# Attention stage of layer 1: softmax normalisation moved from the Vector engine to GpSimd, with two output-sum buffers

A Trainium2 kernel in raw Bass, reviewed for correctness before it was run.

## The reference

~~~python
import numpy as np
import jax
import jax.numpy as jnp
def _softmax(x, axis=-1):
    return jax.nn.softmax(x, axis=axis)
def _gelu(x):
    return jax.nn.gelu(x, approximate=True)
def _silu(x):
    return jax.nn.silu(x)
def _sigmoid(x):
    return jax.nn.sigmoid(x)
def _layernorm(x, axis=-1, eps=1e-05):
    m = jnp.mean(x, axis=axis, keepdims=True)
    v = jnp.var(x, axis=axis, keepdims=True)
    return (x - m) / jnp.sqrt(v + eps)
def _scatter_add(tgt, idx, src, axis=0):
    return tgt.at[idx].add(src)
def _segment_sum(src, seg, n):
    return jax.ops.segment_sum(src, seg, n)
kernel_name = 'mk_seq_postln_d2_jaxref_r8_0aea3e'
def setup_inputs(seed: int=0):
    np.random.seed(seed)
    _w = jnp.asarray
    def _L0_attn_setup():
        import jax, jax.numpy as jnp
        import numpy as np
        N_HEADS = 16
        SCALE = 8.0
        key = jax.random.key(seed)
        k1, k2, k3, k4 = jax.random.split(key, 4)
        b, n, d_model, inner = (8, 256, 128, 128)
        x = jax.random.normal(k1, (b, n, d_model), dtype=jnp.float32)
        Wqkv = jax.random.normal(k2, (3 * inner, d_model), dtype=jnp.float32) * (1.0 / np.sqrt(d_model))
        Wproj = jax.random.normal(k3, (d_model, inner), dtype=jnp.float32) * (1.0 / np.sqrt(inner))
        bproj = jax.random.normal(k4, (d_model,), dtype=jnp.float32) * 0.01
        return {'x': x, 'Wqkv': Wqkv, 'Wproj': Wproj, 'bproj': bproj}
    _L0_attn_in = _L0_attn_setup()
    def _L0_ffn_setup():
        import jax, jax.numpy as jnp
        import numpy as np
        B, S, D, O, E, K = (4, 256, 128, 128, 8, 2)
        key = jax.random.key(seed)
        ks = jax.random.split(key, 5)
        scale_in = 1.0 / np.sqrt(D)
        x = jax.random.normal(ks[0], (B, S, D), dtype=jnp.float32)
        gate_w = jax.random.uniform(ks[1], (E, D), jnp.float32, -scale_in, scale_in)
        gate_b = jax.random.uniform(ks[2], (E,), jnp.float32, -scale_in, scale_in)
        expert_w = jax.random.uniform(ks[3], (E, D, O), jnp.float32, -scale_in, scale_in)
        expert_b = jax.random.uniform(ks[4], (E, O), jnp.float32, -scale_in, scale_in)
        return {'x': x, 'gate_w': gate_w, 'gate_b': gate_b, 'expert_w': expert_w, 'expert_b': expert_b}
    _L0_ffn_in = _L0_ffn_setup()
    def _L1_attn_setup():
        import jax, jax.numpy as jnp
        import numpy as np
        D = 128
        H = 16
        DH = D // H
        B, N = (4, 128)
        key = jax.random.key(seed)
        k0, k1, k2 = jax.random.split(key, 3)
        x = jax.random.normal(k0, (B, N, D), jnp.float32)
        Wkqv = jax.random.normal(k1, (H, D, 2 * D + DH), jnp.float32) * 0.02
        bkqv = jnp.zeros((H, 2 * D + DH), jnp.float32)
        Wp = jax.random.normal(k2, (D, D), jnp.float32) * 0.02
        bp = jnp.zeros((D,), jnp.float32)
        return {'x': x, 'Wkqv': Wkqv, 'bkqv': bkqv, 'Wp': Wp, 'bp': bp}
    _L1_attn_in = _L1_attn_setup()
    def _L1_ffn_setup():
        import jax, jax.numpy as jnp
        import numpy as np
        E = 8
        K = 2
        D = 128
        H = 342
        B, S = (2, 256)
        def _moe_forward(x, centroid, Wg, bg, W1, b1, W2, b2):
            T = x.shape[0] * x.shape[1]
            xs = x.reshape(T, D)
            d2 = jnp.sum(xs * xs, axis=-1, keepdims=True) + jnp.sum(centroid * centroid, axis=-1)[None, :] - 2.0 * (xs @ centroid.T)
            dist = jnp.sqrt(jnp.maximum(d2, 1e-12))
            w, sel = jax.lax.top_k(dist, K)
            w = jax.nn.softmax(w.astype(jnp.float32), axis=1).astype(x.dtype)
            we = jnp.zeros((T, E), dtype=x.dtype).at[jnp.arange(T)[:, None], sel].add(w)
            out = jnp.zeros_like(xs)
            for e in range(E):
                h = jax.nn.silu(xs @ Wg[e] + bg[e]) * (xs @ W1[e] + b1[e])
                out = out + we[:, e:e + 1] * (h @ W2[e] + b2[e])
            return out.reshape(x.shape)
        key = jax.random.key(seed)
        ks = jax.random.split(key, 9)
        scale = 0.02
        return {'x': jax.random.normal(ks[0], (B, S, D), dtype=jnp.float32), 'centroid': jax.random.normal(ks[1], (E, D), dtype=jnp.float32), 'Wg': jax.random.normal(ks[2], (E, D, H), dtype=jnp.float32) * scale, 'bg': jnp.zeros((E, H), dtype=jnp.float32), 'W1': jax.random.normal(ks[3], (E, D, H), dtype=jnp.float32) * scale, 'b1': jnp.zeros((E, H), dtype=jnp.float32), 'W2': jax.random.normal(ks[4], (E, H, D), dtype=jnp.float32) * scale, 'b2': jnp.zeros((E, D), dtype=jnp.float32)}
    _L1_ffn_in = _L1_ffn_setup()
    _d = {'L0_attn_x': _L0_attn_in['x'], 'L0_attn_Wqkv': _L0_attn_in['Wqkv'], 'L0_attn_Wproj': _L0_attn_in['Wproj'], 'L0_attn_bproj': _L0_attn_in['bproj'], 'L0_ffn_gate_w': _L0_ffn_in['gate_w'], 'L0_ffn_gate_b': _L0_ffn_in['gate_b'], 'L0_ffn_expert_w': _L0_ffn_in['expert_w'], 'L0_ffn_expert_b': _L0_ffn_in['expert_b'], 'L1_attn_Wkqv': _L1_attn_in['Wkqv'], 'L1_attn_bkqv': _L1_attn_in['bkqv'], 'L1_attn_Wp': _L1_attn_in['Wp'], 'L1_attn_bp': _L1_attn_in['bp'], 'L1_ffn_centroid': _L1_ffn_in['centroid'], 'L1_ffn_Wg': _L1_ffn_in['Wg'], 'L1_ffn_bg': _L1_ffn_in['bg'], 'L1_ffn_W1': _L1_ffn_in['W1'], 'L1_ffn_b1': _L1_ffn_in['b1'], 'L1_ffn_W2': _L1_ffn_in['W2'], 'L1_ffn_b2': _L1_ffn_in['b2']}
    _x0 = _d['L0_attn_x']
    _d['L0_attn_x'] = jax.random.normal(jax.random.fold_in(jax.random.key(seed), 1), (16, 512, 128), dtype=_x0.dtype)
    del _x0
    return _d
def reference(L0_attn_x, L0_attn_Wqkv, L0_attn_Wproj, L0_attn_bproj, L0_ffn_gate_w, L0_ffn_gate_b, L0_ffn_expert_w, L0_ffn_expert_b, L1_attn_Wkqv, L1_attn_bkqv, L1_attn_Wp, L1_attn_bp, L1_ffn_centroid, L1_ffn_Wg, L1_ffn_bg, L1_ffn_W1, L1_ffn_b1, L1_ffn_W2, L1_ffn_b2):
    def _L0_attn_ref(x, Wqkv, Wproj, bproj):
        import jax, jax.numpy as jnp
        import numpy as np
        N_HEADS = 16
        SCALE = 8.0
        b, n, _ = x.shape
        qkv = jnp.einsum('bnm,fm->bnf', x, Wqkv)
        qkv = qkv.reshape(b, n, N_HEADS, -1)
        dh = qkv.shape[3] // 3
        q, k, v = (qkv[..., :dh], qkv[..., dh:2 * dh], qkv[..., 2 * dh:])
        scores = jnp.einsum('bnhd,bngd->bnhg', q, k) / SCALE
        attn = jax.nn.softmax(scores, axis=-1)
        out = jnp.einsum('bnhg,bngd->bnhd', attn, v)
        out = out.reshape(b, n, -1)
        return jnp.einsum('bni,mi->bnm', out, Wproj) + bproj
    def _L0_ffn_ref(x, gate_w, gate_b, expert_w, expert_b):
        import jax, jax.numpy as jnp
        import numpy as np
        B, S, D, O, E, K = (4, 256, 128, 128, 8, 2)
        logits = jnp.einsum('bsd,ed->bse', x, gate_w) + gate_b
        if K < E:
            topv, topi = jax.lax.top_k(logits, K)
            keep = jax.nn.one_hot(topi, E, dtype=jnp.float32).sum(axis=-2)
            logits = jnp.where(keep > 0, logits, -jnp.inf)
        gate_score = jax.nn.softmax(logits, axis=-1)
        expert_out = jnp.einsum('bsd,edo->bseo', x, expert_w) + expert_b
        out = jnp.einsum('bseo,bse->bso', expert_out, gate_score)
        return out
    def _L1_attn_ref(x, Wkqv, bkqv, Wp, bp):
        import jax, jax.numpy as jnp
        import numpy as np
        D = 128
        H = 16
        DH = D // H
        B, N = (4, 128)
        Bm, Nm, Dm = x.shape
        y = jnp.einsum('bnd,hde->bhne', x, Wkqv) + bkqv[None, :, None, :]
        k = y[..., :Dm]
        q = y[..., Dm:2 * Dm]
        v = y[..., 2 * Dm:]
        A = jnp.einsum('bhnd,bhmd->bhnm', q, k) / jnp.sqrt(jnp.float32(Dm))
        mask = jnp.tril(jnp.ones((Nm, Nm), dtype=bool))
        A = jnp.where(mask[None, None], A, -jnp.inf)
        A = jax.nn.softmax(A, axis=-1)
        sa = jnp.einsum('bhnm,bhmd->bnhd', A, v).reshape(Bm, Nm, Dm)
        return sa @ Wp + bp
    def _L1_ffn_ref(x, centroid, Wg, bg, W1, b1, W2, b2):
        import jax, jax.numpy as jnp
        import numpy as np
        E = 8
        K = 2
        D = 128
        H = 342
        B, S = (2, 256)
        def _moe_forward(x, centroid, Wg, bg, W1, b1, W2, b2):
            T = x.shape[0] * x.shape[1]
            xs = x.reshape(T, D)
            d2 = jnp.sum(xs * xs, axis=-1, keepdims=True) + jnp.sum(centroid * centroid, axis=-1)[None, :] - 2.0 * (xs @ centroid.T)
            dist = jnp.sqrt(jnp.maximum(d2, 1e-12))
            w, sel = jax.lax.top_k(dist, K)
            w = jax.nn.softmax(w.astype(jnp.float32), axis=1).astype(x.dtype)
            we = jnp.zeros((T, E), dtype=x.dtype).at[jnp.arange(T)[:, None], sel].add(w)
            out = jnp.zeros_like(xs)
            for e in range(E):
                h = jax.nn.silu(xs @ Wg[e] + bg[e]) * (xs @ W1[e] + b1[e])
                out = out + we[:, e:e + 1] * (h @ W2[e] + b2[e])
            return out.reshape(x.shape)
        return _moe_forward(x, centroid, Wg, bg, W1, b1, W2, b2)
    x = L0_attn_x
    x = _layernorm(x + _L0_attn_ref(x, L0_attn_Wqkv, L0_attn_Wproj, L0_attn_bproj), axis=-1)
    x = _layernorm(x + _L0_ffn_ref(x, L0_ffn_gate_w, L0_ffn_gate_b, L0_ffn_expert_w, L0_ffn_expert_b), axis=-1)
    x = _layernorm(x + _L1_attn_ref(x, L1_attn_Wkqv, L1_attn_bkqv, L1_attn_Wp, L1_attn_bp), axis=-1)
    x = _layernorm(x + _L1_ffn_ref(x, L1_ffn_centroid, L1_ffn_Wg, L1_ffn_bg, L1_ffn_W1, L1_ffn_b1, L1_ffn_W2, L1_ffn_b2), axis=-1)
    return x
_drawn_inputs = setup_inputs
def setup_inputs(seed=0):
    import zlib
    import numpy as np
    out = dict(_drawn_inputs(seed))
    spreads = {'L1_attn_bkqv': (0.0, 0.372),
     'L1_attn_bp': (0.0, 0.1),
     'L1_ffn_bg': (0.0, 0.8),
     'L1_ffn_b1': (0.0, 0.8),
     'L1_ffn_b2': (0.0, 0.447)}
    factors = {'L1_attn_Wkqv': 8.0,
     'L1_attn_Wp': 2.737,
     'L1_ffn_Wg': 7.464,
     'L1_ffn_W1': 7.396,
     'L1_ffn_W2': 6.721}
    for name, (base, spread) in spreads.items():
        noise = np.random.default_rng([zlib.crc32(name.encode()), seed]).standard_normal(out[name].shape)
        drawn = base * np.exp(spread * noise) if base else spread * noise
        out[name] = jnp.asarray(drawn.astype(out[name].dtype))
    for name, factor in factors.items():
        out[name] = (out[name] * factor).astype(out[name].dtype)
    return out
~~~

## The kernel before

This version passed the check below.

Parts that the change does not touch are left out, as marked.

~~~python
from contextlib import ExitStack
import concourse.bass as bass
from concourse import mybir
ALU = mybir.AluOpType
ACT = mybir.ActivationFunctionType
F32 = mybir.dt.float32
BF16 = mybir.dt.bfloat16
F16 = mybir.dt.float16
U32 = mybir.dt.uint32
I32 = mybir.dt.int32
AX_X = mybir.AxisListType.X
P = 128
H = 16
DH = P // H
E = 8
EPS = 1e-5
MASKED = -1e30
def when(eng, semaphore, count):
    if not isinstance(count, int) or count > 0:
        eng.wait_ge(semaphore, count)
def wait_alone(eng, semaphore, count, passed):
    eng.wait_ge(semaphore, count)
# ... lines 23 to 34 left out
def layer0(nc, sh, xT_in, wqkv, wproj, bproj, gate_w, gate_b, expert_w, expert_b, wv1, keep):
    x_all, xT_all, v_all, ident, ones = keep
    NP = sh.tiles // 2
    HH = H * H
    sems = []
    with ExitStack() as ctx:
        def sb(name, shape, dt=F32):
            return ctx.enter_context(nc.sbuf_tensor(name, shape, dt))
        def pb(name):
            return ctx.enter_context(nc.psum_tensor(name, [P, 4 * P], F32))
        def sem(name):
            sems.append(nc.alloc_semaphore(name))
# ... lines 47 to 122 left out
        NWEIGHTS = 8
        GATE_STEPS = 8
# ... lines 125 to 140 left out
        with nc.Block() as block:
# ... lines 142 to 178 left out
            def _(pool):
# ... lines 180 to 190 left out
                def by_head(t):
                    return t[:, :].rearrange("p (h g) -> p h g", g=H)
                def normalise(u, j):
                    s = 2 * u + j
                    pool.wait_ge(recips_ready, s + 1)
                    when(pool, pv_multiplied, 2 * s)
                    pool.tensor_tensor(by_head(probs), by_head(exps),
                                       exp_rec[:, :].unsqueeze(2).to_broadcast([P, 2 * H, H]),
                                       ALU.mult).then_inc(probs_ready, 1)
                def pv_products(u, j, a):
                    s = 2 * u + j
                    pool.wait_ge(probs_ready, s + 1)
                    when(pool, pv_summed, 2 * (s - 1) + a + 1)
                    pool.tensor_tensor(
# ... lines 205 to 207 left out
                        kv[j][:, (2 * a + 1) * P:(2 * a + 2) * P].rearrange("p (g d) -> p g d", d=DH)
                        .unsqueeze(2).to_broadcast([P, H, H, DH]), ALU.mult).then_inc(pv_multiplied, 1)
                def pairs(t):
                    return t[:, :].rearrange("p (a c) -> p a c", c=2)
                def inverse1(u, j):
# ... lines 213 to 219 left out
                    pool.wait_ge(var1_ready, 2 * s + 1)
                    pool.tensor_tensor(rstd1[:, :], var1[:, :], minus_half[:, :], ALU.pow).then_inc(rstd1_made, 1)
                    pool.wait_ge(rstd1_made, s + 1)
                    pool.wait_ge(var1_ready, 2 * (s + 1))
                    pool.tensor_tensor(shift1[:, :], mean1[:, :], rstd1[:, :], ALU.mult).then_inc(shift1_ready, 1)
                def inverse2(u, j):
                    s = 2 * u + j
                    wait_alone(pool, moments2, 2 * (s + 1), pool_passed)
                    when(pool, x2_ready, 2 * s)
                    pool.tensor_tensor(var2[:, :], pairs(mv2)[:, :, 1], eps_pair[:, :], ALU.add)\
                        .then_inc(var2_ready, 1)
                    pool.tensor_scalar(mean2[:, :], pairs(mv2)[:, :, 0], -1.0, 0.0, ALU.mult, ALU.add)\
                        .then_inc(var2_ready, 1)
                    pool.wait_ge(var2_ready, 2 * s + 1)
                    pool.tensor_tensor(rstd2[:, :], var2[:, :], minus_half[:, :], ALU.pow).then_inc(rstd2_made, 1)
                    pool.wait_ge(rstd2_made, s + 1)
                    pool.wait_ge(var2_ready, 2 * (s + 1))
                    pool.tensor_tensor(shift2[:, :], mean2[:, :], rstd2[:, :], ALU.mult).then_inc(shift2_ready, 1)
                def step(u, j, part):
                    if part[2]:
                        normalise(*before(u, j, 1))
                    if part[3]:
                        inverse1(*before(u, j, 2))
# ... lines 243 to 372 left out
            def _(act):
# ... lines 374 to 409 left out
                def apply_gates(u, j, a, half):
# ... lines 411 to 414 left out
                    for e in range(4 * half, 4 * half + 4):
                        last = act.activation(tile(gated[a], e), tile(ps_y[half], e % 4), ACT.Copy,
                                              scale=gates[:, a * E + e:a * E + e + 1])
                    last.then_inc(gated_ready, 1)
                def copy_gT(u, j):
                    s = 2 * u + j
# ... lines 421 to 442 left out
                def copy_v(u, j):
                    s = 2 * u + j
                    act.wait_ge(v_ps, s + 1)
                    for a in range(2):
                        act.copy(v_heads[:, bass.ds(u, 1), :, 2 * j + a:2 * j + a + 1, 0:DH]
                                 .rearrange("p b h k c -> p (b h k) c"),
                                 tile(ps_v, a).rearrange("p (h c) -> p h c", h=H)).then_inc(v_sb, 1)
# ... lines 450 to 483 left out
            def _(dve):
# ... lines 485 to 509 left out
                def qk_products(u, j, a):
# ... lines 511 to 513 left out
                    dve.tensor_tensor(
                        tile(qk_prod, a, HH * DH).rearrange("p (h g d) -> p h g d", h=H, g=H),
                        ps_qkv[a][:, 0:P].rearrange("p (h d) -> p h d", h=H).unsqueeze(2)
                        .to_broadcast([P, H, H, DH]),
                        kv[j][:, 2 * a * P:(2 * a + 1) * P].rearrange("p (g d) -> p g d", g=H)
                        .unsqueeze(1).to_broadcast([P, H, H, DH]), ALU.mult).then_inc(qk_multiplied, 1)
                def gate(u, j):
                    s = 2 * u + j
# ... lines 522 to 538 left out
                    dve.tensor_tensor(picked[:, :].rearrange("p (a e r) -> p a e r", a=2, r=2),
                                      iota[:, :].rearrange("p (a e r) -> p a e r", a=2, r=2),
                                      index.unsqueeze(2).to_broadcast(by_rank), ALU.is_equal).then_inc(gate_step, 1)
                    dve.wait_ge(gate_step, base + 4)
                    weights = ps_gw.rearrange("p (a r) -> p a r", r=2)
                    dve.reciprocal(weights[:, :, 0], ps_gden).then_inc(gate_step, 1)
                    dve.wait_ge(gate_step, base + 6)
                    dve.tensor_tensor(weights[:, :, 1], gexp[:, :], weights[:, :, 0], ALU.mult).then_inc(gate_step, 1)
                    dve.wait_ge(gate_step, base + 7)
                    dve.tensor_tensor(weighted[:, :].rearrange("p (a e r) -> p a e r", a=2, r=2),
                                      picked[:, :].rearrange("p (a e r) -> p a e r", a=2, r=2),
                                      weights.unsqueeze(2).to_broadcast(by_rank), ALU.mult).then_inc(gate_step, 1)
                    dve.wait_ge(gate_step, base + 8)
                    when(dve, gT_ps, s)
# ... lines 553 to 557 left out
                def qk_sums(u, j):
                    s = 2 * u + j
                    dve.wait_ge(qk_multiplied, 2 * (s + 1))
                    when(dve, scores_shifted, 2 * s)
                    dve.tensor_reduce(ps_scores[:, :], by_head(qk_prod[:, :], DH), AX_X, ALU.add)\
                       .then_inc(scores_summed, 1)
                def find_max(u, j):
# ... lines 565 to 567 left out
                def shift_scores(u, j):
# ... lines 569 to 571 left out
                    for a in range(2):
                        dve.tensor_tensor(by_head(tile(shifted, a, HH)), by_head(tile(ps_scores, a, HH)),
                                          tile(score_max, a, H).unsqueeze(2).to_broadcast([P, H, H]),
                                          ALU.subtract).then_inc(scores_shifted, 1)
                def exp_sums(u, j):
                    s = 2 * u + j
                    when(dve, recips_ready, s)
                    for a in range(2):
                        dve.wait_ge(exps_ready, 2 * s + a + 1)
                        dve.tensor_reduce(tile(exp_sum, a, H), by_head(tile(exps, a, HH)), AX_X, ALU.add)\
                           .then_inc(exps_summed, 1)
                def exp_recips(u, j):
                    s = 2 * u + j
                    dve.wait_ge(exps_summed, 2 * (s + 1))
                    when(dve, probs_ready, s)
                    dve.reciprocal(exp_rec[:, :], exp_sum[:, :]).then_inc(recips_ready, 1)
                def step(u, j, part):
                    if part[3]:
# ... lines 590 to 600 left out
                        shift_scores(u, j)
                        exp_sums(u, j)
                        exp_recips(u, j)
                steps(dve, step)
    nc.clear_and_free_semaphores(sems)
    nc.all_engine_barrier()
def attention1(nc, sh, wqT, wkT, bq, keep, sa_all):
    xT_all, v_all, ident = keep
    S, B = sh.seq, sh.blocks
    NK = sh.batches * H
    PV = DH + 1
    PARTS = 3
    RAISE = 2.0 ** 15
    SCALE = float(P) ** -0.5
    with ExitStack() as ctx:
        def sb(name, shape, dt=F32):
            return ctx.enter_context(nc.sbuf_tensor(name, shape, dt))
        def sem(name):
            return ctx.enter_context(nc.semaphore(name))
        wq = sb("wq_sb", [P, H * P])
        wk = sb("wk_sb", [P, H * P])
        bq_sb = sb("bq_sb", [P, H])
        m_all = sb("m_all", [P, H * P])
        mb_all = sb("mb_all", [P, H])
        m_head = [sb(f"m_head{j}", [P, P]) for j in range(2)]
        mask = sb("mask", [P, S])
        qm = [sb(f"qm{j}", [P, S]) for j in range(2)]
        neg_max = sb("neg_max", [P, B])
        probs = [sb(f"p{i}", [P, (i + 1) * P]) for i in range(B)]
        groups = ((3,), (2, 0), (1,))
        width = [sum(i + 1 for i in group) * P for group in groups]
        group_of = {3: (0, 0), 2: (1, 0), 0: (1, 3 * P), 1: (2, 0)}
        leadT = [sb(f"leadT{g}", [P, n], F16) for g, n in enumerate(width)]
        restT = [sb(f"restT{g}", [P, n], F16) for g, n in enumerate(width)]
        v_parts = [sb(f"v_parts{j}", [P, B * PARTS * PV], BF16) for j in range(2)]
        v_rest = sb("v_rest", [P, B * PV])
        out_sum, recip = sb("out_sum", [P, B * PV]), sb("recip", [P, B])
        ps_low, ps_s2, ps_s3, ps_t0, ps_t1 = (
            ctx.enter_context(nc.psum_tensor(name, [P, S], F32)) for name in ("ps_low", "ps_s2", "ps_s3", "ps_t0", "ps_t1"))
        ps_s = (ps_low[:, 2 * P:3 * P], ps_low[:, 0:2 * P], ps_s2[:, 0:3 * P], ps_s3[:, :])
        ps_t = (ps_t0, ps_t1, ps_t0)
        ps_m = (ps_low, ps_s2, ps_s3, ps_t0)
        ps_qm = ctx.enter_context(nc.psum_tensor("ps_qm", [P, S], F32))
        ps_o = ctx.enter_context(nc.psum_tensor("ps_o", [P, S], F32))
        out_ps = ps_o[:, 0:B * PARTS * PV].rearrange("p (i n) -> p i n", n=PARTS * PV)
        weights_in = sem("b_weights_in")
        consts_zeroed, consts_made = sem("b_consts_zeroed"), sem("b_consts_made")
        m_ps, m_sb = sem("m_ps"), sem("m_sb")
        mb_ps, mb_sb = sem("mb_ps"), sem("mb_sb")
        m_head_ready = sem("m_head_ready")
        qm_ps, qm_sb = sem("qm_ps"), sem("qm_sb")
        scores_ps = {i: sem(f"scores_ps{i}") for i in (1, 2, 3)}
        max_ready = [sem(f"max_ready{i}") for i in range(B)]
        probs_ready = [sem(f"probs_ready{i}") for i in range(B)]
        pT_ps = [sem(f"pT_ps{g}") for g in range(3)]
        lead_ready = [sem(f"lead_ready{g}") for g in range(3)]
        rest_ready = [sem(f"rest_ready{g}") for g in range(3)]
        v_rest_step, v_parts_ready, out_summed = sem("v_rest_step"), sem("v_parts_ready"), sem("out_summed")
        passed, passed_dve = sem("b_passed"), sem("b_passed_dve")
        out_ready_ps = sem("out_ready_ps")
        recips_ready, out_ready = sem("b_recips_ready"), sem("out_ready")
        def steps(step):
            def one(k):
                step(k // 2, k % 2, k + 1 < NK, k >= 1, k < NK)
            def run(eng):
                for k in range(4):
                    one(k)
                with eng.Fori(1, NK // 4 - 1) as v:
                    for j in range(4):
                        step(2 * v + j // 2, j % 2, True, True, True)
                for k in range(NK - 4, NK + 1):
                    one(k)
            return run
        def before(u, j, k):
            return u + (j - k) // 2, (j - k) % 2
        sa_steps = sa_all[:, :].rearrange("p (k i c) -> p k i c", i=B, c=DH)
        def sequence(u):
            return u // (H // 2)
        with nc.Block() as block:
            @block.sync
            def _(sp):
                sp.dma_start(wq[:, :], wqT).then_inc(weights_in, 16)
                sp.dma_start(wk[:, :], wkT).then_inc(weights_in, 16)
                sp.dma_start(bq_sb[:, :], bq).then_inc(weights_in, 16)
            @block.gpsimd
            def _(pool):
                pool.memset(mask[:, :], 0.0).then_inc(consts_zeroed, 1)
                pool.wait_ge(consts_zeroed, 1)
                pool.affine_select(out=mask[:, 3 * P:4 * P], in_=mask[:, 3 * P:4 * P], compare_op=ALU.is_ge,
                                   fill=MASKED, base=0, pattern=[[-1, P]], channel_multiplier=1)\
                    .then_inc(consts_made, 1)
                pool.wait_ge(m_sb, H // 4)
                def load_head(u, j):
                    k = 2 * u + j
                    when(pool, qm_ps, k - 1)
                    pool.tensor_copy(m_head[j][:, :], m_all[:, bass.ds((k % H) * P, P)])\
                        .then_inc(m_head_ready, 1)
                def split_values(u, j):
                    k = 2 * u + j
                    parts = v_parts[j][:, :].rearrange("p (i s c) -> p i s c", s=PARTS, c=PV)
                    rest = v_rest[:, :].rearrange("p (i c) -> p i c", c=PV)
                    values = v_all[:, bass.ds(k * B * PV, B * PV)].rearrange("p (i c) -> p i c", c=PV)
                    when(pool, out_ready_ps, k - 1)
                    pool.sem_inc(passed, 1)
                    pool.tensor_copy(parts[:, :, 0, :], values).then_inc(v_parts_ready, 1)
                    wait_alone(pool, v_parts_ready, 3 * k + 1, passed)
                    pool.tensor_tensor(rest, values, parts[:, :, 0, :], ALU.subtract).then_inc(v_rest_step, 1)
                    wait_alone(pool, v_rest_step, k + 1, passed)
                    pool.tensor_copy(parts[:, :, 1, :], rest).then_inc(v_parts_ready, 1)
                    pool.wait_ge(v_parts_ready, 3 * k + 2)
                    pool.tensor_tensor(parts[:, :, 2, :], rest, parts[:, :, 1, :], ALU.subtract)\
                        .then_inc(v_parts_ready, 1)
                def step(u, j, nxt, last, this):
                    if nxt:
                        load_head(*before(u, j, -1))
                        split_values(*before(u, j, -1))
                load_head(0, 0)
                split_values(0, 0)
                steps(step)(pool)
            @block.tensor
            def _(pe):
                pe.wait_ge(weights_in, 48)
                for g in range(H // 4):
                    for h in range(4 * g, 4 * g + 4):
                        mm = pe.matmul(ps_m[g][:, (h % 4) * P:(h % 4 + 1) * P], wq[:, h * P:(h + 1) * P],
                                       wk[:, h * P:(h + 1) * P], start=True, stop=True)
                    mm.then_inc(m_ps, 1)
                for h in range(H):
                    mm = pe.matmul(ps_qm[:, h:h + 1], wk[:, h * P:(h + 1) * P], bq_sb[:, h:h + 1],
                                   start=True, stop=True)
                mm.then_inc(mb_ps, 1)
                pe.wait_ge(m_sb, H // 4)
                pe.wait_ge(mb_sb, 1)
                def queries(u, j):
                    k = 2 * u + j
                    pe.wait_ge(m_head_ready, k + 1)
                    when(pe, qm_sb, k)
                    pe.matmul(ps_qm[:, :], m_head[j][:, :], xT_all[:, bass.ds(sequence(u) * S, S)],
                              start=True, stop=True).then_inc(qm_ps, 1)
                def scores(u, j, i):
                    k = 2 * u + j
                    pe.wait_ge(qm_sb, k + 1)
                    for n in ((1, 0) if i == 1 else (i,)):
                        when(pe, probs_ready[n], k)
                        mm = pe.matmul(ps_s[n], qm[j][:, n * P:(n + 1) * P],
                                       xT_all[:, bass.ds(sequence(u) * S, (n + 1) * P)], start=True, stop=True)
                    mm.then_inc(scores_ps[i], 1)
                def turn(u, j, g):
                    k = 2 * u + j
                    if g == 0:
                        when(pe, rest_ready[2], k)
                    if g == 1:
                        when(pe, rest_ready[1], k)
# ... lines 754 to 762 left out
                def weighted_values(u, j):
                    k = 2 * u + j
                    pe.wait_ge(v_parts_ready, 3 * (k + 1))
                    when(pe, out_summed, k)
                    for i in (3, 2, 0, 1):
                        g, at = group_of[i]
                        pe.wait_ge(rest_ready[g], k + 1)
                        for n in range(i + 1):
                            for part in (leadT[g], restT[g]):
                                mm = pe.matmul(out_ps[:, i, :], part[:, at + n * P:at + (n + 1) * P],
                                               v_parts[j][:, n * PARTS * PV:(n + 1) * PARTS * PV],
                                               start=(n == 0 and part is leadT[g]), stop=(n == i and part is restT[g]))
                    mm.then_inc(out_ready_ps, 1)
                def step(u, j, nxt, last, this):
                    b = before(u, j, 1)
                    if last:
                        turn(*b, 0)
                    if this:
                        scores(u, j, 3)
                    if last:
                        turn(*b, 1)
                    if this:
                        scores(u, j, 2)
                    if last:
                        turn(*b, 2)
                    if nxt:
                        queries(*before(u, j, -1))
                    if this:
                        scores(u, j, 1)
                    if last:
                        weighted_values(*b)
                queries(0, 0)
                steps(step)(pe)
            @block.scalar
            def _(act):
# ... lines 798 to 817 left out
                def copy_lead(u, j, g):
# ... lines 819 to 821 left out
                    act.activation(leadT[g][:, :], ps_t[g][:, 0:width[g]], ACT.Copy, scale=RAISE)\
                       .then_inc(lead_ready[g], 1)
                def step(u, j, nxt, last, this):
                    b = before(u, j, 1)
                    if last:
                        copy_lead(*b, 0)
                        copy_lead(*b, 1)
                    if this:
                        exponentials(u, j, 3)
                    if last:
                        copy_lead(*b, 2)
                    if this:
                        exponentials(u, j, 2)
                    if nxt:
                        copy_queries(*before(u, j, -1))
                    if this:
                        exponentials(u, j, 1)
                        exponentials(u, j, 0)
                copy_queries(0, 0)
                steps(step)(act)
            @block.vector
            def _(dve):
                dve.wait_ge(consts_made, 1)
                def mask_and_max(u, j, i):
                    k = 2 * u + j
                    n = (i + 1) * P
                    wait_alone(dve, scores_ps[max(i, 1)], k + 1, passed_dve)
                    dve.tensor_tensor_reduce(out=ps_s[i], in0=ps_s[i], in1=mask[:, S - n:S],
                                             scale=-1.0, scalar=3e38, op0=ALU.add, op1=ALU.min,
                                             accum_out=neg_max[:, i:i + 1]).then_inc(max_ready[i], 1)
                def take_rest(u, j, g):
                    k = 2 * u + j
                    dve.wait_ge(lead_ready[g], k + 1)
                    when(dve, out_ready_ps, k)
                    dve.scalar_tensor_tensor(out=restT[g][:, :], in0=ps_t[g][:, 0:width[g]], scalar=RAISE,
                                             in1=leadT[g][:, :], op0=ALU.mult, op1=ALU.subtract)\
                       .then_inc(rest_ready[g], 1)
                def normalise(u, j):
                    k = 2 * u + j
                    sums = out_sum[:, :].rearrange("p (i c) -> p i c", c=PV)
                    dve.wait_ge(out_ready_ps, k + 1)
                    when(dve, out_ready, k)
                    dve.tensor_reduce(sums, out_ps.rearrange("p i (s c) -> p i c s", s=PARTS), AX_X, ALU.add)\
                       .then_inc(out_summed, 1)
                    dve.wait_ge(out_summed, k + 1)
                    dve.reciprocal(recip[:, :], sums[:, :, DH]).then_inc(recips_ready, 1)
                    dve.wait_ge(recips_ready, k + 1)
                    dve.tensor_tensor(sa_steps[:, bass.ds(k, 1), :, :].rearrange("p k i c -> p (k i) c"),
                                      sums[:, :, 0:DH], recip[:, :].unsqueeze(2).to_broadcast([P, B, DH]),
                                      ALU.mult).then_inc(out_ready, 1)
                def step(u, j, nxt, last, this):
                    b = before(u, j, 1)
                    if last:
                        take_rest(*b, 0)
                    if this:
                        mask_and_max(u, j, 3)
                    if last:
                        take_rest(*b, 1)
                    if this:
                        mask_and_max(u, j, 2)
                    if last:
                        take_rest(*b, 2)
                    if this:
                        mask_and_max(u, j, 1)
                        mask_and_max(u, j, 0)
                    if last:
                        normalise(*b)
                steps(step)(dve)
def skewed(eng, n, begin, ahead, depth, stride, step):
    def one(s):
        step(s // stride, s % stride, lambda p: 0 <= s - p < n)
    whole = (n - ahead - begin) // stride * stride
    for s in range(begin):
        one(s)
    first, j0 = begin // stride, begin % stride
    with eng.Fori(first, first + whole // stride) as u:
        for j in range(j0, j0 + stride):
            step(u + j // stride, j % stride, lambda p: True)
    for s in range(begin + whole, n + depth):
        one(s)
def earlier(u, j, p, stride=2):
    return u + (j - p) // stride, (j - p) % stride
ROW = P + 1
NOWHERE = 1 << 22
def route1(nc, sh, wp, bp, bv1, cT, keep, sa_all, routing, expert_loads):
    x_all, ident, ones = keep
    rows_dram, squares_all, tile_expert, tile_row = routing
    B, S = sh.blocks, sh.seq
    NG, NT, LIST, TILES = sh.batches, sh.tiles, sh.list_rows, sh.listed_tiles
    with ExitStack() as ctx:
        def sb(name, shape, dt=F32):
            return ctx.enter_context(nc.sbuf_tensor(name, shape, dt))
        def sem(name):
            return ctx.enter_context(nc.semaphore(name))
        wp_sb, bp_sb = sb("wp_sb", [P, P]), sb("bp_sb", [1, P])
        bv_sb, bias = sb("bv_sb", [P, 1]), sb("r_bias", [1, P])
        cT_sb, cT2, csq_in, csq = sb("cT_sb", [P, E]), sb("cT2", [P, E]), sb("csq_in", [P, E]), sb("csq", [1, E])
        ones_col = sb("ones_col", [P, 1])
        iota = sb("r_iota", [P, B * E])
        list_base = sb("list_base", [P, E])
        place_in_tile = sb("place_in_tile", [P, 1])
        minus_half = sb("r_minus_half", [P, B])
        before16, ones16 = sb("before16", [P, P], BF16), sb("ones16", [P, P], BF16)
# ... lines 925 to 945 left out
        def pb(name):
            return ctx.enter_context(nc.psum_tensor(name, [P, S], F32))
# ... lines 948 to 964 left out
        NORM = 2 * B + 2
        PICK = 2 * B + 4
        PLACE = 4
# ... lines 968 to 971 left out
        def by_tile(t, n):
            return t[:, :].rearrange("p (i c) -> p i c", c=n)
        sa_groups = sa_all[:, :].rearrange("p (g h i c) -> p g h i c", h=H, i=B, c=DH)
        with nc.Block() as block:
            @block.sync
# ... lines 977 to 998 left out
            def _(pool):
# ... lines 1000 to 1016 left out
                pool.wait_ge(consts_made, 1)
                pool.tensor_scalar(list_base[:, :], iota[:, 0:E], float(LIST), 0.0, ALU.mult, ALU.add)\
                    .then_inc(consts_made, 1)
                pool.wait_ge(consts_made, 9)
                def inverse3(u, j):
                    g = 2 * u + j
                    pool.wait_ge(norm3_step, NORM * (g + 1))
                    pool.tensor_tensor(rstd3[:, :], var3[:, :], minus_half[:, :], ALU.pow).then_inc(rstd3_ready, 1)
                def scatter(u, j):
                    g = 2 * u + j
# ... lines 1027 to 1111 left out
            def _(act):
                act.wait_ge(consts_made, 9)
                def copy_sa(u, j):
                    g = 2 * u + j
                    when(act, saT_ps, g)
                    act.copy(sa_tile[:, :].rearrange("p (i h c) -> p h i c", h=H, c=DH),
                             sa_groups[:, bass.ds(g, 1), :, :, :].rearrange("p g h i c -> p (g h) i c"))\
                       .then_inc(sa_copied, 1)
# ... lines 1120 to 1159 left out
            def _(dve):
                dve.wait_ge(weights_in, 64)
                dve.wait_ge(consts_made, 9)
                dve.tensor_scalar(cT2[:, :], cT_sb[:, :], -2.0, None, ALU.mult).then_inc(c_squared, 1)
                dve.tensor_tensor(csq_in[:, :], cT_sb[:, :], cT_sb[:, :], ALU.mult).then_inc(c_squared, 1)
                dve.tensor_copy(base[:, :], list_base[:, :]).then_inc(c_ready, 1)
                dve.wait_ge(csq_ps, 1)
# ... lines 1167 to 1184 left out
                def norm3(u, j):
# ... lines 1186 to 1190 left out
                    for i in range(B):
                        dve.tensor_scalar(blk(x3[j], i), blk(r3, i), mv3[:, 2 * i:2 * i + 1], rstd3[:, i:i + 1],
                                          ALU.subtract, ALU.mult).then_inc(x3_ready, 1)
                def square_distances(u, j):
                    g = 2 * u + j
# ... lines 1196 to 1201 left out
                def pick(u, j):
# ... lines 1203 to 1218 left out
                    for r in range(2):
                        dve.tensor_tensor(by_tile(picked[r][j], E), by_tile(iota, E),
                                          idxs[:, :, r:r + 1].to_broadcast([P, B, E]), ALU.is_equal)\
                           .then_inc(pick_step, 1)
                    dve.wait_ge(pick_step, base_count + 2 * B + 4)
# ... lines 1224 to 1226 left out
                def find_places(u, j):
# ... lines 1228 to 1231 left out
                    dve.tensor_tensor(by_tile(place, E), ps_place[:, 0:B * E].rearrange("p (i c) -> p i c", c=E),
                                      base[:, :].unsqueeze(1).to_broadcast([P, B, E]), ALU.add)\
                       .then_inc(place_step, 1)
                    dve.wait_ge(place_step, count + 1)
                    dve.tensor_tensor(base[:, :], base[:, :], ps_place[:, B * E:(B + 1) * E], ALU.add)\
                       .then_inc(place_step, 1)
                    for r in range(2):
                        when(dve, slot_step, 4 * g + 2 * r)
                        dve.tensor_tensor(masked[:, :], place[:, :], picked[r][j][:, :], ALU.mult)\
                           .then_inc(slot_step, 1)
                        dve.wait_ge(slot_step, 4 * g + 2 * r + 1)
# ... lines 1243 to 1276 left out
                dve.wait_ge(table_step, 5)
                dve.tensor_tensor_scan(end, one, tiles, 0.0, ALU.mult, ALU.add).then_inc(table_step, 1)
                dve.tensor_scalar(jump, tiles, float(-P), float(LIST), ALU.mult, ALU.add).then_inc(table_step, 1)
                dve.wait_ge(table_step, 7)
                by_expert = passed_end[:, :].rearrange("p (e n) -> p e n", e=E)
                dve.tensor_tensor(by_expert, number[:, :].unsqueeze(1).to_broadcast([1, E, TILES]),
                                  end.unsqueeze(2).to_broadcast([1, E, TILES]), ALU.is_ge).then_inc(table_step, 1)
                dve.wait_ge(table_step, 8)
                dve.tensor_tensor(end_terms[:, :].rearrange("p (e n) -> p e n", e=E), by_expert,
                                  jump.unsqueeze(2).to_broadcast([1, E, TILES]), ALU.mult).then_inc(table_step, 1)
                expert_f, moved, row_f = (sum_f[:, n * TILES:(n + 1) * TILES] for n in range(3))
                dve.tensor_reduce(expert_f, passed_end[:, :].rearrange("p (e n) -> p n e", e=E), AX_X, ALU.add)\
# ... lines 1289 to 1298 left out
def experts1(nc, sh, weights, ident, routing, dist_all, results):
    wg_sb, w1_sb, w2_sb, bg_sb, b1_sb, b2_sb = weights
    rows_dram, squares_all, tile_expert, tile_row = routing
    C, CH, HID, TILES, LIST = sh.chunks, sh.chunk, sh.hidden, sh.listed_tiles, sh.list_rows
    with ExitStack() as ctx:
        def sb(name, shape, dt=F32):
            return ctx.enter_context(nc.sbuf_tensor(name, shape, dt))
        def sem(name):
            return ctx.enter_context(nc.semaphore(name))
# ... lines 1308 to 1310 left out
        R = 8
# ... lines 1312 to 1319 left out
        def pb(name):
            return ctx.enter_context(nc.psum_tensor(name, [P, 4 * P], F32))
# ... lines 1322 to 1336 left out
        with nc.Block() as block:
# ... lines 1338 to 1356 left out
            def _(pool):
# ... lines 1358 to 1365 left out
                def distances(g):
                    pool.tensor_tensor(dist_all[:, bass.ds(g * D2, D2)], squares_all[:, bass.ds(g * D2, D2)],
                                       half[:, :], ALU.pow).then_inc(dist_ready, 1)
                def step(u, r, alive):
                    if alive(2):
# ... lines 1371 to 1464 left out
            def _(dve):
# ... lines 1466 to 1477 left out
                def multiply(u, r):
# ... lines 1479 to 1482 left out
                    when(dve, hT_ps, n - 1)
                    dve.tensor_tensor(hid[j][:, :], up[j][:, :], silu[j][:, :], ALU.mult).then_inc(hid_ready, 1)
                def finish(u, r):
                    n = R * u + r
# ... lines 1487 to 1499 left out
def combine1(nc, sh, x_all, dist_all, results, out):
    B, S, NG = sh.blocks, sh.seq, sh.batches
    with ExitStack() as ctx:
        def sb(name, shape, dt=F32):
            return ctx.enter_context(nc.sbuf_tensor(name, shape, dt))
        def sem(name):
            return ctx.enter_context(nc.semaphore(name))
# ... lines 1507 to 1522 left out
        NORM = 2 * B + 3
# ... lines 1524 to 1529 left out
        with nc.Block() as block:
# ... lines 1531 to 1587 left out
            def _(dve):
# ... lines 1589 to 1592 left out
                dve.wait_ge(weights_step, 1)
                dve.reciprocal(weights[:, :, 0], wden[:, :]).then_inc(weights_step, 1)
                dve.wait_ge(weights_step, 2)
                dve.tensor_tensor(weights[:, :, 1], wexp[:, :], weights[:, :, 0], ALU.mult).then_inc(weights_step, 1)
                def add(u, j):
                    g = 4 * u + j
# ... lines 1599 to 1618 left out
                def norm(u, j):
# ... lines 1620 to 1622 left out
                    for i in range(B):
                        dve.tensor_scalar(blk(x4[j % 2], i), blk(r4[j % 2], i), mv[j % 2][:, 2 * i:2 * i + 1],
                                          rstd[j % 2][:, i:i + 1], ALU.subtract, ALU.mult).then_inc(x4_ready, 1)
                def step(u, j, alive):
                    if alive(0):
# ... lines 1628 to 1631 left out
def two_layers(nc, sh, xT, wqkv, wproj, bproj, gate_w, gate_b, expert_w, expert_b, wqT, wkT, bq, wv1, bv1,
               wp, bp, cT, wg, bg, w1, b1, w2, b2, out):
    with ExitStack() as ctx:
        def sb(name, shape):
            return ctx.enter_context(nc.sbuf_tensor(name, shape, F32))
# ... lines 1637 to 1640 left out
        tile_expert = ctx.enter_context(nc.sbuf_tensor("tile_expert", [1, sh.listed_tiles], I32))
        tile_row = ctx.enter_context(nc.sbuf_tensor("tile_row", [1, sh.listed_tiles], I32))
        with ExitStack() as two_stages:
            xT_all = two_stages.enter_context(nc.sbuf_tensor("xT_all", [P, sh.tokens], F32))
            v_all = two_stages.enter_context(nc.sbuf_tensor("v_all", [P, sh.tiles * H * (DH + 1)], F32))
            layer0(nc, sh, xT, wqkv, wproj, bproj, gate_w, gate_b, expert_w, expert_b, wv1,
                   (x_all, xT_all, v_all, ident, ones))
            sa_all = ctx.enter_context(nc.sbuf_tensor("sa_all", [P, sh.tokens], F32, side="right"))
            attention1(nc, sh, wqT, wkT, bq, (xT_all, v_all, ident), sa_all)
        rows_dram = nc.dram_tensor("rows_dram", [E * sh.list_rows + E * P, ROW], F32).ap()
        results = nc.dram_tensor("results", [2 * sh.tokens, P], F32).ap()
        routing = (rows_dram, squares_all, tile_expert, tile_row)
        with ExitStack() as expert_stages:
            def sb2(name, shape):
                return expert_stages.enter_context(nc.sbuf_tensor(name, shape, F32))
# ... lines 1656 to 1697 left out
def kernel(**inputs):
# ... lines 1699 to 1707 left out
    for name, a in laid_out(inputs).items():
        arrays[f"in_{name}"] = a
        args.append(nc.dram_tensor(f"in_{name}", a.shape, _mybir.dt.from_np(a.dtype), kind="ExternalInput").ap())
    out = nc.dram_tensor("out_x", (batch * seq, P), _mybir.dt.float32, kind="ExternalOutput").ap()
# ... lines 1712 to 1715 left out
~~~

## The change

The per-head normalisation of the layer-1 attention output is split. The Vector engine only sums the three parts out of PSUM into one of two `out_sum` buffers. GpSimd then forms the reciprocal as a power of -1 and multiplies the values into `sa_all`. This takes two instructions and their waits off the Vector engine for each of the 256 heads, and the second sum buffer lets it run a head ahead of GpSimd.

~~~diff
--- before.py
+++ after.py
@@ -633,9 +633,10 @@
         leadT = [sb(f"leadT{g}", [P, n], F16) for g, n in enumerate(width)]
         restT = [sb(f"restT{g}", [P, n], F16) for g, n in enumerate(width)]
         v_parts = [sb(f"v_parts{j}", [P, B * PARTS * PV], BF16) for j in range(2)]
         v_rest = sb("v_rest", [P, B * PV])
-        out_sum, recip = sb("out_sum", [P, B * PV]), sb("recip", [P, B])
+        out_sum = [sb(f"out_sum{j}", [P, B * PV]) for j in range(2)]
+        recip, minus_one = sb("recip", [P, B]), sb("minus_one", [P, B])
         ps_low, ps_s2, ps_s3, ps_t0, ps_t1 = (
             ctx.enter_context(nc.psum_tensor(name, [P, S], F32)) for name in ("ps_low", "ps_s2", "ps_s3", "ps_t0", "ps_t1"))
         ps_s = (ps_low[:, 2 * P:3 * P], ps_low[:, 0:2 * P], ps_s2[:, 0:3 * P], ps_s3[:, :])
         ps_t = (ps_t0, ps_t1, ps_t0)
@@ -684,9 +685,10 @@
                 sp.dma_start(bq_sb[:, :], bq).then_inc(weights_in, 16)
             @block.gpsimd
             def _(pool):
                 pool.memset(mask[:, :], 0.0).then_inc(consts_zeroed, 1)
-                pool.wait_ge(consts_zeroed, 1)
+                pool.memset(minus_one[:, :], -1.0).then_inc(consts_zeroed, 1)
+                pool.wait_ge(consts_zeroed, 2)
                 pool.affine_select(out=mask[:, 3 * P:4 * P], in_=mask[:, 3 * P:4 * P], compare_op=ALU.is_ge,
                                    fill=MASKED, base=0, pattern=[[-1, P]], channel_multiplier=1)\
                     .then_inc(consts_made, 1)
                 pool.wait_ge(m_sb, H // 4)
@@ -709,12 +711,23 @@
                     pool.tensor_copy(parts[:, :, 1, :], rest).then_inc(v_parts_ready, 1)
                     pool.wait_ge(v_parts_ready, 3 * k + 2)
                     pool.tensor_tensor(parts[:, :, 2, :], rest, parts[:, :, 1, :], ALU.subtract)\
                         .then_inc(v_parts_ready, 1)
+                def divide(u, j):
+                    k = 2 * u + j
+                    sums = out_sum[j][:, :].rearrange("p (i c) -> p i c", c=PV)
+                    pool.wait_ge(out_summed, k + 1)
+                    pool.tensor_tensor(recip[:, :], sums[:, :, DH], minus_one[:, :], ALU.pow).then_inc(recips_ready, 1)
+                    pool.wait_ge(recips_ready, k + 1)
+                    pool.tensor_tensor(sa_steps[:, bass.ds(k, 1), :, :].rearrange("p k i c -> p (k i) c"),
+                                       sums[:, :, 0:DH], recip[:, :].unsqueeze(2).to_broadcast([P, B, DH]),
+                                       ALU.mult).then_inc(out_ready, 1)
                 def step(u, j, nxt, last, this):
                     if nxt:
                         load_head(*before(u, j, -1))
                         split_values(*before(u, j, -1))
+                    if last:
+                        divide(*before(u, j, 1))
                 load_head(0, 0)
                 split_values(0, 0)
                 steps(step)(pool)
             @block.tensor
@@ -855,21 +868,15 @@
                     when(dve, out_ready_ps, k)
                     dve.scalar_tensor_tensor(out=restT[g][:, :], in0=ps_t[g][:, 0:width[g]], scalar=RAISE,
                                              in1=leadT[g][:, :], op0=ALU.mult, op1=ALU.subtract)\
                        .then_inc(rest_ready[g], 1)
-                def normalise(u, j):
+                def sum_parts(u, j):
                     k = 2 * u + j
-                    sums = out_sum[:, :].rearrange("p (i c) -> p i c", c=PV)
+                    sums = out_sum[j][:, :].rearrange("p (i c) -> p i c", c=PV)
                     dve.wait_ge(out_ready_ps, k + 1)
-                    when(dve, out_ready, k)
+                    when(dve, out_ready, k - 1)
                     dve.tensor_reduce(sums, out_ps.rearrange("p i (s c) -> p i c s", s=PARTS), AX_X, ALU.add)\
                        .then_inc(out_summed, 1)
-                    dve.wait_ge(out_summed, k + 1)
-                    dve.reciprocal(recip[:, :], sums[:, :, DH]).then_inc(recips_ready, 1)
-                    dve.wait_ge(recips_ready, k + 1)
-                    dve.tensor_tensor(sa_steps[:, bass.ds(k, 1), :, :].rearrange("p k i c -> p (k i) c"),
-                                      sums[:, :, 0:DH], recip[:, :].unsqueeze(2).to_broadcast([P, B, DH]),
-                                      ALU.mult).then_inc(out_ready, 1)
                 def step(u, j, nxt, last, this):
                     b = before(u, j, 1)
                     if last:
                         take_rest(*b, 0)
@@ -884,9 +891,9 @@
                     if this:
                         mask_and_max(u, j, 1)
                         mask_and_max(u, j, 0)
                     if last:
-                        normalise(*b)
+                        sum_parts(*b)
                 steps(step)(dve)
 def skewed(eng, n, begin, ahead, depth, stride, step):
     def one(s):
         step(s // stride, s % stride, lambda p: 0 <= s - p < n)
~~~

## The check

The check is the build for the chip, then a run in the instruction-level simulator with its race detector on. The run must end, and the outputs must be finite and agree with the reference within bounds. The ways it can end:

A. it passes
B. a data race: two accesses to the same memory (SBUF, PSUM or DRAM) that nothing orders, a PSUM bank conflict among them
C. a semaphore race: a wait that different increments can meet, or an increment or clear that is not ordered with a wait and can change what the wait sees
D. deadlock or hang: instructions wait on each other for ever, whether the build finds the cycle, the simulator stops, or the run times out
E. NaN or inf turns up in an output or on the way
F. wrong values: finite, but they differ from the reference by more than the check allows
G. a read of memory that was never written or still holds another tile's data, or an access out of bounds
H. the build refuses the kernel: no space, an operand or instruction that the hardware rules do not allow, or a check of the builder such as low-precision accumulation
I. the chip stops the program with an error

## The review, before the run

Sizes: `NK = sh.batches * H` = 16 × 16 = 256 heads. GpSimd's `step(k)` does `load_head(k+1)`, `split_values(k+1)`, then `divide(k-1)`.

**`out_sum[j]`.** Vector writes it for head k after `when(dve, out_ready, k - 1)`, so the multiplies of heads 0..k-2 are done. Head k-2 is the last reader of that parity. GpSimd reads after `pool.wait_ge(out_summed, k + 1)`. Safe, in the unrolled steps and in the loop alike, since `before` gives the right parity.

**PSUM `ps_o`.** The PE still waits for `out_summed` ≥ k, and Vector is still the only reader. Unchanged.

**`minus_one`.** It is written once, and `pool.wait_ge(consts_zeroed, 2)` needs both memsets. Safe. `mask` is still ordered by `consts_made`.

**Semaphore counts.** Each head adds one to `out_summed`, `recips_ready` and `out_ready`, each from a single engine. No wait can be met by the wrong increment.

**Deadlock.** `divide(k-2)` ends GpSimd step k-1 and needs `sum_parts(k-2)`. That needs `weighted_values(k-2)`, which in PE order follows `queries(k)`. `queries(k)` needs `load_head(k)`, which GpSimd issues before that `divide`. `sum_parts(k-2)` also needs `out_ready` ≥ k-3, which `divide(k-4)` supplies two GpSimd steps earlier. No cycle.

**Build.** All operands of the new GpSimd instructions are in SBUF and float32. Pool already uses `ALU.pow`, broadcast operands and `bass.ds` offsets elsewhere. The extra SBUF is 144 + 16 bytes per partition.

**Numerics.** The denominator is a positive sum of exponentials, and power -1 is its reciprocal. No NaN is expected.

**`sa_all` after the stage.** The old final Vector multiply also had no explicit consumer wait inside the block. The block's end therefore already had to order it, and should do so for GpSimd too.

**`recip`.** This is the place that deserves the least trust. It stays a single buffer. For every head the power writes it and the multiply reads it. Read-after-write is closed by `pool.wait_ge(recips_ready, k + 1)`. The reverse hazard, the next head's power overwriting it while the previous multiply reads, used to be closed by `when(dve, out_ready, k)` ahead of the whole sequence. That wait is now on Vector, is one head looser, and GpSimd never waits on `out_ready`.

In steady state something else covers it. Between multiply(k-1) and power(k), GpSimd runs `split_values(k+2)` and waits on its own later `v_parts_ready` increments. With in-order completion these imply that the multiply has finished.

The tail has no such cover:
- At k = 255, `nxt` is false, so GpSimd does only `divide(254)`.
- At k = 256 it does only `divide(255)`.
- Before power(255) the only wait is `out_summed` ≥ 256.
- `sum_parts(255)` waited for `out_ready` ≥ 254, which covers the multiplies of heads 0..253 only. Multiply(254) raises it to 255, and nobody waits for that.

So the read of `recip` by multiply(254) and its overwrite by power(255) are ordered by GpSimd program order alone.

The rest of the kernel does not rely on that. `when(pool, pv_multiplied, 2 * s)` guards `probs` against GpSimd's own earlier reads. `dve.wait_ge(place_step, count + 1)` stands between reading and rewriting `base`. `when(dve, slot_step, 4 * g + 2 * r)` does the same for `masked`, and `when(dve, recips_ready, s)` for `exp_sum`. Such waits in tuned code suggest that the race detector wants a semaphore even within one engine.

The Trainium skill's "GPSIMD Engine Reference" says that completion does not hold back the next Pool instruction. Each core owns the same 16 partitions in both instructions, so silicon would probably give the right values. The detector need not reason that way. A second `recip` buffer, or a GpSimd wait for `out_ready` ≥ k before the power, would close it.

Chances: A 0.38, B 0.53, C 0.03, D 0.02, E 0.01, F 0.01, G 0.01, H 0.01, I 0.00

Forecast: B

## The result

The version failed with a data race.

~~~text
RaceCondition: Single-core race (core 0)
WRITE(recip) without proper synchronization with prior op READ(recip) which is Pool instruction #2155, but this WRITE is only synchronized with Pool instructions through #2154.
Prior Instruction I-3199 :  PL TensorTensor wait:S[b_recips_ready]>=254 out=[dt.float32@sa_all_set+8096:[[8192, 128], [1, 32]]] in=[dt.float32@out_sum1_set:[[36, 128], [9, 4], [1, 8]], dt.float32@recip_set:[[4, 128], [1, 4], [0, 8]]] op=AluOpType.mult  update:S[out_ready]++1
Current Instruction I-3201 :  PL TensorTensor wait:S[out_summed]>=255 out=[dt.float32@recip_set:[[4, 128], [1, 4]]] in=[dt.float32@out_sum0_set+8:[[36, 128], [9, 4]], dt.float32@minus_one_set:[[4, 128], [1, 4]]] op=AluOpType.pow  update:S[b_recips_ready]++1
~~~

## The repair

A later version passed the same check. Against the failing version:

~~~diff
--- before.py
+++ after.py
@@ -709,19 +709,20 @@
                     pool.tensor_tensor(rest, values, parts[:, :, 0, :], ALU.subtract).then_inc(v_rest_step, 1)
                     wait_alone(pool, v_rest_step, k + 1, passed)
                     pool.tensor_copy(parts[:, :, 1, :], rest).then_inc(v_parts_ready, 1)
                     pool.wait_ge(v_parts_ready, 3 * k + 2)
                     pool.tensor_tensor(parts[:, :, 2, :], rest, parts[:, :, 1, :], ALU.subtract)\
                         .then_inc(v_parts_ready, 1)
                 def divide(u, j):
                     k = 2 * u + j
                     sums = out_sum[j][:, :].rearrange("p (i c) -> p i c", c=PV)
-                    pool.wait_ge(out_summed, k + 1)
+                    wait_alone(pool, out_summed, k + 1, passed)
+                    when(pool, out_ready, k)
                     pool.tensor_tensor(recip[:, :], sums[:, :, DH], minus_one[:, :], ALU.pow).then_inc(recips_ready, 1)
                     pool.wait_ge(recips_ready, k + 1)
                     pool.tensor_tensor(sa_steps[:, bass.ds(k, 1), :, :].rearrange("p k i c -> p (k i) c"),
                                        sums[:, :, 0:DH], recip[:, :].unsqueeze(2).to_broadcast([P, B, DH]),
                                        ALU.mult).then_inc(out_ready, 1)
                 def step(u, j, nxt, last, this):
                     if nxt:
                         load_head(*before(u, j, -1))
                         split_values(*before(u, j, -1))
~~~

## Why

The fault is that `divide` keeps one `recip` for all heads, and `divide` has no wait of its own for the last reader of it. For head k the power writes `recip[:, :]` and the multiply reads it. The read after the write is ordered by `pool.wait_ge(recips_ready, k + 1)`. The next head's write after that read has no such wait: the only other one in `divide` is `pool.wait_ge(out_summed, k + 1)`, which does not order it for the last two heads.

Before the change, Vector ran the multiply, and a reciprocal in the power's place, behind `when(dve, out_ready, k)`. That wait held head k until the multiplies of heads 0 to k-1 were done. The change moved the instructions to GpSimd and left the wait on Vector, loosened to `when(dve, out_ready, k - 1)`. That count suits the two `out_sum` buffers but is one head short for the single `recip`.

The message counts out as follows:
- **The read.** It waits for `b_recips_ready` >= 254, so k + 1 = 254 and it is the multiply of head 253. Its output offset agrees: 8096 / 32 = 253, and it reads `out_sum1`, the odd buffer.
- **The write.** It waits for `out_summed` >= 255, so it is the power of head 254.
- **What that wait proves.** `sum_parts` of head 254 had waited for `out_ready` >= 253, which covers the multiplies of heads 0 to 252. The multiply of head 253 is the one that raises `out_ready` to 254, and nobody had waited for that.

The tool says GpSimd was synchronised "through #2154" while the read is #2155. This fits the wait on `recips_ready`, which proves only the power of head 253.

Earlier heads escape because `divide(k)` runs in step k + 1, after `split_values(k+2)`. That function waits for GpSimd's own `v_parts_ready` and `v_rest_step` increments, made by instructions issued after the previous multiply. While `nxt` holds, the `out_summed` wait gives a second cover: the PE runs `weighted_values(k)` after `queries(k+2)`, which waits for `load_head(k+2)`, also issued after that multiply. With NK = 256 heads, `nxt` is `k + 1 < NK`, so step 254 still splits values for head 255 but step 255 does not. Step 255 therefore goes straight into `divide(254)`, with only the `out_summed` wait between the multiply of 253 and the power of 254. The PE has no `queries` in its step 255 either. That no earlier head was reported fits this cover. The power of head 255 has the same gap; the message names only that of head 254.

The line that cures the fault is `when(pool, out_ready, k)` ahead of the power. For k = 254 it asks for 254, a count that only the multiply of head 253 completes. It is a real order between the two accesses. It cannot block for ever, because the multiply it waits for is earlier in GpSimd's own program.

The other changed line turns the `out_summed` wait into `wait_alone(pool, out_summed, k + 1, passed)`, with the same semaphore and count. As far as `wait_alone` is printed, it adds nothing to the order of read and write. Why the form changed once a second wait follows it is not settled: the lines after the start of `wait_alone` are left out. The new wait without `wait_alone` is not run.

Two `recip` buffers should also do. The power of head k would then follow the multiply of head k-2, which `sum_parts(k)` already waits for. This is not run.

`minus_one`, the `consts_zeroed` count of 2 and the use of `ALU.pow` have nothing to do with the fault. The two `out_sum` buffers are themselves safely ordered, but they are what the wait on `out_ready` was loosened for.

## On a chip

Harm is unlikely but not shown either way. The Trainium skill's "GPSIMD Engine Reference" says each core serves the same 16 partitions of every instruction and starts the next one only when it has finished its share; by the code, both instructions use `recip` on the same partitions, so a core should have read its values before it overwrites them. This is an inference from that page and the code, and nothing was run on a chip.

## The review in hindsight

The review forecast B and named the right buffer and hazard: `recip`, read by one head's multiply and overwritten by the next head's power, with only GpSimd program order between them.

The deciding step was to ask what the moved wait had protected besides `out_sum`, and then to walk the last steps, where `nxt` is false and `split_values` no longer gives accidental cover. Comparing this with the kernel's other same-engine waits, such as those around `base` and `masked`, then tipped it towards the detector objecting.

There is one real slip. The review writes "At k = 255, `nxt` is false, so GpSimd does only `divide(254)`", but then takes the multiply of head 254 and the power of head 255 as the uncovered pair. Its own sentence on the steady state puts `split_values(k+2)` between the multiply of k-1 and the power of k. For k = 254 that would be head 256, which does not exist. The first bare pair is therefore the multiply of 253 and the power of 254, one head earlier, and that is the pair the tool reported.

## What to carry to other kernels

When work moves from one engine to another, list every buffer that the old engine's waits protected, including scratch that stays single while its neighbour is doubled. A wait loosened by one trip for a double buffer no longer guards a single one. This check wanted a semaphore for a write after a read on GpSimd itself, even from one Pool instruction to a later one. Walk the first and last trips separately, because waits belonging to other work can hide the gap in the steady state and vanish at the end.
